# A change to a kernel

A Trainium2 kernel in raw Bass. Each change is traced through the code before it is run; then its result is given, and at the end why.

## The inputs

From the reference program:

~~~python
kernel_name = 'mk_vit_tower_d1_tok_img256_r4_f797e7'
~~~

The reference program's inputs, by name, type and shape:

~~~text
x: float32 [64, 1, 96, 96]
L0_tok_conv_w: float32 [4, 1, 2, 2]
L0_tok_conv_b: float32 [4]
L0_tok_wq: float32 [64, 64]
L0_tok_bq: float32 [64]
L0_tok_wk: float32 [64, 64]
L0_tok_bk: float32 [64]
L0_tok_wv: float32 [64, 64]
L0_tok_bv: float32 [64]
L0_tok_wo: float32 [64, 64]
L0_tok_bo: float32 [64]
L0_attn_nu_log: float32 [64]
L0_attn_theta_log: float32 [64]
L0_attn_gamma_log: float32 [64]
L0_attn_B_re: float32 [64, 64]
L0_attn_B_im: float32 [64, 64]
L0_attn_C_re: float32 [64, 64]
L0_attn_C_im: float32 [64, 64]
L0_ffn_ln1_w: float32 [64]
L0_ffn_ln2_w: float32 [64]
L0_ffn_wq: float32 [64, 64]
L0_ffn_wk: float32 [32, 64]
L0_ffn_wv: float32 [32, 64]
L0_ffn_wo: float32 [64, 64]
L0_ffn_router_w: float32 [8, 64]
L0_ffn_w1: float32 [8, 170, 64]
L0_ffn_w2: float32 [8, 64, 170]
L0_ffn_w3: float32 [8, 170, 64]
~~~

## The kernel

This version passes the check below. Parts that the changes do not touch are left out, as marked.

~~~python
import numpy as np
from contextlib import ExitStack
import concourse.bass as bass
from concourse import mybir
D = 64
S = 144
IMAGES = 64
SIDE = 96
PAIRS = 4
GROUPS = IMAGES // (2 * PAIRS)
ROUNDS = GROUPS // 2
W = PAIRS * S
HW = W // 2
HS = S // 2
QA = 128
QB = S - QA
BANDS = SIDE // 8
CH = 4
NH, NKV, HD = 4, 2, 16
HP = 32
NE, HID = 8, 170
UT = 128 // NE
TILES = -(-HID // UT)
EH = TILES * 128
CHUNKS = 3
CW = 2 * W // CHUNKS
QW = CW // 2
TC = 96
NTC = W // TC
C_ID, C_AVG, C_CEN, C_HM, C_ROPE, C_PRI, C_NEG = 0, 128, 256, 384, 392, 680, 688
C_DUP = C_NEG + S
C_END = C_DUP + 256
def constants():
# ... lines 34 to 44 left out
    c[:, C_ROPE:C_ROPE + S] = np.tile(np.cos(emb).T, (8, 1))
    c[:, C_ROPE + S:C_ROPE + 2 * S] = np.tile(np.sin(emb).T, (8, 1))
# ... lines 47 to 58 left out
NR = 14
(R_WQ, R_WK, R_WO, R_CRE, R_CIM, R_WQ2, R_WK2, R_WV2, R_WO2, R_WO3, R_RT, R_BRE, R_BIM, R_WV) = range(NR)
NV = 9
V_BQ, V_BK, V_BV, V_BO, V_NU, V_TH, V_GA, V_L1, V_L2 = range(NV)
V_CW, V_CB = NV, NV + 4 * CH
V_END = V_CB + CH
def lay_out(a):
# ... lines 66 to 84 left out
    for k, n in enumerate(("tok_bq", "tok_bk", "tok_bv", "tok_bo", "attn_nu_log", "attn_theta_log", "attn_gamma_log",
                           "ffn_ln1_w", "ffn_ln2_w")):
        v[:, k] = np.tile(a["L0_" + n], 2)
# ... lines 88 to 96 left out
def vit_tower(nc, x, small, vectors, up1, up3, down, consts, experts, out):
    fp32, bf16, f32r = mybir.dt.float32, mybir.dt.bfloat16, mybir.dt.float32r
    ALU, ACT, AX = mybir.AluOpType, mybir.ActivationFunctionType, mybir.AxisListType
    PI = float(np.pi)
    ctx = ExitStack()
    with ctx:
        def sb(name, shape, dt=fp32):
            return ctx.enter_context(nc.sbuf_tensor(name, shape, dt))
        class Count:
            def __init__(self, name, per):
                self.sem, self.per = ctx.enter_context(nc.semaphore(name)), per
            def at(self, r, n, st=0):
                return r * (2 * self.per) + st * self.per + n
        def one(name):
            return ctx.enter_context(nc.semaphore(name))
        cst = sb("cst", [128, C_END])
        ident = cst[:, C_ID:C_ID + 128]
# ... lines 114 to 119 left out
        wt = sb("wt", [128, NR - 1, 128])
# ... lines 121 to 136 left out
        rot_cos, rot_sin = sb("rot_cos", [128, S]), sb("rot_sin", [128, S])
        decay = sb("decay", [128, W])
        def both(name, shape, dt=fp32):
            return [sb(f"{name}{st}", shape, dt) for st in range(2)]
        NT = 2 * NTC
        HH = 5
        img = both("img", [TC, 768])
        y = both("y", [TC, CH, 192])
        t4 = both("t4", [128, 4, W])
        km = both("km", [128, 8, W])
# ... lines 147 to 152 left out
        k2 = both("k2", [128, W])
        vt = both("vt", [128, 2 * PAIRS, 128])
        pt = both("pt", [128, 4 * QA])
        ex = both("ex", [128, 2, 3, 4])
        rl, re, rk, rs1, rs2, rt = (both(n, [TC, NT, NE]) for n in ("rl", "re", "rk", "rs1", "rs2", "rt"))
        rm = both("rm", [TC, 6, NT])
        wtok = both("wtok", [TC, NT, 40])
        ot = both("ot", [TC, NTC, 128])
        wrow = both("wrow", [128, 2 * W], f32r)
        xs = both("xs", [128, 2 * W], f32r)
        sg = sb("sg", [128, 2, CW])
        tg = sb("tg", [128, 3, CW])
        hh = sb("hh", [128, HH, CW])
        wbs = sb("wbs", [128, 2, CW])
        zin = [t[:, 0:2] for t in km]
        z = [t[:, 2:4] for t in km]
        ab = [t[:, 4:6] for t in km]
        xn = [t[:, 6] for t in km]
        xf = [t[:, 7] for t in km]
        qf = [t[:, 2] for t in km]
# ... lines 173 to 177 left out
        pw = [(t[:, 0, 0:4 * QA], t[:, 3, 0:4 * QA]) for t in t4]
        qt = [t[:, 1, 0:4 * QA] for t in t4]
        on = [t[:, 2, 0:2 * S] for t in t4]
        kmf = [t[:, :, :].rearrange("q h w -> q (h w)") for t in km]
        up = [kmf[0][:, 0:EH], kmf[0][:, EH:2 * EH]]
        raw = kmf[1][:, 0:3 * 128].rearrange("q (a b) -> q a b", a=3)
        rot_t = kmf[1][:, 3 * 128:3 * 128 + S]
        sel_raw = kmf[1][:, 4 * 128 + S:5 * 128 + S]
        PS = ctx.enter_context(nc.psum_tensor("PS", [128, 8, 512], fp32))
# ... lines 187 to 194 left out
        s_q, s_k, s_v, s_qe, s_ke, s_ve = (Count(n, c) for n, c in (
            ("s_q", 1), ("s_k", 1), ("s_v", 1), ("s_qe", 1), ("s_ke", 2), ("s_ve", 1)))
        U1 = 2 * PAIRS
        (s_s1, s_m1, s_e1, s_i1, s_n1, s_t1, s_pt1, s_o1) = (
            Count(n, U1) for n in ("s_s1", "s_m1", "s_e1", "s_i1", "s_n1", "s_t1", "s_pt1", "s_o1"))
        s_h1 = Count("s_h1", PAIRS)
        norms = [{k: Count(f"s_{k}{n}", 1) for k in ("cen", "sq", "var", "ln", "inv", "rs", "nx")} for n in range(4)]
        s_b, s_rm, s_ra, s_sc = Count("s_b", 2), Count("s_rm", 4), Count("s_ra", 2), Count("s_sc", 2)
        s_rb, s_rc, s_y, s_h2 = Count("s_rb", 4), Count("s_rc", 2), Count("s_y", 1), Count("s_h2", 1)
        s_q2, s_k2, s_rp, s_rq, s_km = Count("s_q2", 1), Count("s_k2", 1), Count("s_rp", 4), Count("s_rq", 2), Count("s_km", 4)
        s_kd = Count("s_kd", 4)
        s_v2, s_v2e = Count("s_v2", 1), Count("s_v2e", 1)
        KINDS = 3
        U2 = PAIRS * KINDS
# ... lines 209 to 213 left out
        TOPK = 18
# ... lines 215 to 217 left out
        N = 2 * CHUNKS * TILES
# ... lines 219 to 222 left out
        def halves(st, k):
            return PS[:, 4 * st + k:4 * st + k + 2, 0:HW]
        def quads(ap):
            return ap.rearrange("q (a i s) -> q a i s", a=2, s=S)
        def psum_quads(st, k):
            return halves(st, k).rearrange("q a (i s) -> q a i s", s=S)
        def conv_rows(st, c):
            o = (c % 2) * S
            return PS[:, 4 * st + c // 2, o:o + S].rearrange("q (k i b) -> q k i b", k=3, i=PAIRS)
        def tokens(st, c):
            return xf[st].rearrange("q (i c b k) -> q c k i b", i=PAIRS, c=CH, k=3)[:, c]
        def first(ap):
            return ap.rearrange("q (i s) -> q i s", s=S)[:, :, 0:QA]
        def pair_up(ap):
            return ap.rearrange("q (a w) -> q a w", a=2)
        def per_token(t):
            return t.unsqueeze(1).unsqueeze(1).broadcast_to([128, 2, 2, S])
        def part(t, a):
            return t[:, a * HW:(a + 1) * HW]
        def last_kind(w):
            return 0 <= w < 2 * U2 and w // 2 % KINDS == KINDS - 1
        EARLY = 9
        WROW = 20
        LAG = 3
        WB = 8
        def on_pool(n):
            return n % 3 == 2
        def hidden(r, n):
            if on_pool(n):
                return s_hp.sem, s_hp.at(r, (n + 1) // 3)
            return s_hd.sem, s_hd.at(r, n + 1 - (n + 1) // 3)
# ... lines 254 to 260 left out
            def load(r, st):
                for p in range(2):
                    sp.dma_start(img[st][48 * p:48 * p + 48, :],
                                 xv[bass.ds(r * (2 * PAIRS * BANDS) + st * PAIRS * BANDS + p * half_rows, PAIRS * BANDS), :]
                                 ).then_inc(s_img[st], 16)
            def store(r, st):
                for p in range(2):
                    sp.dma_start(ov[bass.ds(r * (2 * W) + st * W + p * half_tok, W), :].rearrange("(c r) d -> r c d", r=TC),
                                 ot[st][:, :, 64 * p:64 * p + 64]).then_inc(s_out[st], 16)
# ... lines 270 to 295 left out
        def _(pool):
            nc.gpsimd.memset(eps[:, 0:1], 1e-5).then_inc(s_pset, 1)
            nc.gpsimd.memset(eps[:, 1:2], 1e-6).then_inc(s_pset, 1)
            for st in range(2):
                nc.gpsimd.memset(kbd[st][:, :, :, :], 0.0).then_inc(s_pk, 1)
            for st in range(2):
                nc.gpsimd.memset(ot[st][:, :, :], 0.0).then_inc(s_out[st], 1)
                nc.gpsimd.memset(wtok[st][:, :, :], 0.0).then_inc(s_pset, 1)
                nc.gpsimd.memset(wrow[st][:, :].bitcast(fp32), 0.0).then_inc(s_pset, 1)
            with pool.Fori(0, ROUNDS) as r:
                for st in range(2):
                    t = t4[st]
                    pool.wait_ge(s_rm.sem, s_rm.at(r, 2, st))
                    nc.gpsimd.tensor_tensor(zin[st][:, 0], t[:, 0], t[:, 1], ALU.add).then_inc(s_ra.sem, 1)
                    pool.wait_ge(s_rm.sem, s_rm.at(r, 4, st))
                    nc.gpsimd.tensor_tensor(zin[st][:, 1], t[:, 2], t[:, 3], ALU.subtract).then_inc(s_ra.sem, 1)
                for st in range(2):
                    t = t4[st]
                    pool.wait_ge(s_rb.sem, s_rb.at(r, 2, st))
                    nc.gpsimd.tensor_tensor(ab[st][:, 0], t[:, 0], t[:, 1], ALU.subtract).then_inc(s_rc.sem, 1)
                    pool.wait_ge(s_rb.sem, s_rb.at(r, 4, st))
                    nc.gpsimd.tensor_tensor(ab[st][:, 1], t[:, 2], t[:, 3], ALU.add).then_inc(s_rc.sem, 1)
                for n, dst in enumerate((q2, k2)):
                    for st in range(2):
                        t = t4[st]
                        pool.wait_ge(s_rp.sem, r * 8 + 4 * n + 2 * st + 2)
                        nc.gpsimd.tensor_tensor(dst[st][:, :], t[:, 2 * n], t[:, 2 * n + 1], ALU.add).then_inc(s_rq.sem, 1)
                hm = cst[:, C_HM:C_HM + 8].unsqueeze(1).unsqueeze(3).broadcast_to([128, PAIRS, 8, QB])
                for st in range(2):
                    pool.wait_ge(s_rq.sem, r * 4 + 2 + st + 1)
                    q = q2[st][:, :].rearrange("q (i s) -> q i s", s=S)[:, :, QA:].unsqueeze(2).broadcast_to([128, PAIRS, 8, QB])
                    nc.gpsimd.tensor_tensor(qt[st].rearrange("q (i h s) -> q i h s", i=PAIRS, h=8), q, hm, ALU.mult).then_inc(s_qt.sem, 1)
                for st in range(2):
                    pool.wait_ge(s_h3.sem, s_h3.at(r, 2 * PAIRS))
                    nc.gpsimd.tensor_tensor(h2[st][:, :], h2[st][:, :], h3[st][:, :], ALU.add).then_inc(s_h23.sem, 1)
                for n in range(2, N, 3):
                    c = n // TILES
                    pool.wait_ge(s_wbe.sem, s_wbe.at(r, c + 1))
                    pool.wait_ge(s_tg.sem, s_tg.at(r, n + 1))
                    if n >= HH:
                        pool.wait_ge(s_yo.sem, s_yo.at(r, n - HH + 1))
                    nc.gpsimd.tensor_tensor(hh[:, n % HH], tg[:, n % 3], wbs[:, c % 2], ALU.mult).then_inc(s_hp.sem, 1)
        @block.scalar
        def _(act):
            A = nc.scalar.activation
            chain = [0]
            def link(ins):
                chain[0] += 1
                ins.then_inc(s_ach, 1)
                act.wait_ge(s_ach, chain[0])
            def tap0(r, k):
                st, c = k // CH, k % CH
                if c == 0:
                    act.wait_ge(s_img[st], r * 32 + 32)
                A(y[st][:, c, :].rearrange("q (i j) -> q i j", i=4),
                  img[st][:, :].rearrange("q (i a j b) -> q i a j b", i=4, a=2, b=2)[:, :, 0, :, 0], ACT.Identity,
                  bias=cb[:, c:c + 1], scale=cw[:, 4 * c:4 * c + 1]).then_inc(s_cv0.sem, 1)
# ... lines 353 to 370 left out
            with act.Fori(0, ROUNDS) as r:
# ... lines 372 to 382 left out
                def attn1_exp(w):
                    st, u = w % 2, w // 2
                    b, p, e = PS[0:HS, 4 * st + u % 2], pw[st][u % 2], ex[st][0:HS, u % 2]
                    act.wait_ge(s_m1.sem, s_m1.at(r, w + 1))
                    if w >= 4:
                        act.wait_ge(s_t1.sem, s_t1.at(r, w - 3))
                        act.wait_ge(s_i1.sem, s_i1.at(r, w - 3))
                    for p_ in range(2):
                        t = slice(p_ * S, (p_ + 1) * S)
                        last = A(p[0:HS, t], b[:, t], ACT.Exp, bias=e[:, 0, p_:p_ + 1], accum_out=e[:, 1, p_:p_ + 1])
                    last.then_inc(s_e1.sem, 1)
                def attn1_out(w):
                    st = w % 2
                    act.wait_ge(s_t1.sem, s_t1.at(r, w + 1))
                    if w >= 2:
                        act.wait_ge(s_o1.sem, s_o1.at(r, w - 1))
                    A(pt[st][0:HS, 0:2 * S], PS[0:HS, 4 * st + 2, 0:2 * S], ACT.Copy).then_inc(s_pt1.sem, 1)
# ... lines 400 to 405 left out
                def norm(n, e):
# ... lines 407 to 414 left out
                    for st in range(2):
# ... lines 416 to 418 left out
                        if n == 1:
                            A(sq[st], rstd[st], ACT.Exp, scale=-1.0).then_inc(s["inv"].sem, 1)
                        A(rstd[st], rstd[st], ACT.Exp, scale=-0.5).then_inc(s["rs"].sem, 1)
                norm(0, 0)
                norm(1, 0)
                s = norms[2]
                for st in range(2):
                    act.wait_ge(s["sq"].sem, s["sq"].at(r, 1, st))
                    A(rms[st], sq[st], ACT.Ln, bias=eps[:, 1:2]).then_inc(s["ln"].sem, 1)
                    act.wait_ge(s["ln"].sem, s["ln"].at(r, 1, st))
                    A(rms[st], rms[st], ACT.Exp, scale=-0.5).then_inc(s["rs"].sem, 1)
                for st in range(2):
                    act.wait_ge(s_v2.sem, s_v2.at(r, 1, st))
                    A(vt[st][:, 0:PAIRS, :].rearrange("q i e -> q (i e)"), PS[:, 4 * st, :], ACT.Copy)
                    A(vt[st][0:QB, PAIRS:, :].rearrange("q i e -> q (i e)"), PS[0:QB, 4 * st + 1, :],
                      ACT.Copy).then_inc(s_v2e.sem, 1)
                for hf in range(2):
                    for st in range(2):
                        act.wait_ge(s_rq.sem, r * 4 + 2 + st + 1)
                        for h in (NH * hf, NH * hf + 1):
                            A(first(km[st][:, h]), first(k2[st][:, :]), ACT.Copy, scale=cst[:, C_HM + h:C_HM + h + 1]).then_inc(s_km.sem, 1)
                def attn2_exp(w):
                    st, u = w % 2, w // 2
                    b, p, e = PS[:, 4 * st + u % 2], pw[st][u % 2], ex[st][:, u % 2]
                    act.wait_ge(s_m2.sem, s_m2.at(r, w + 1))
                    if w >= 4:
                        act.wait_ge(s_t2.sem, s_t2.at(r, w - 3))
                        act.wait_ge(s_i2.sem, s_i2.at(r, w - 3))
                    if u % KINDS < 2:
                        for h in range(NH):
                            t = slice(h * QA, (h + 1) * QA)
                            last = A(p[:, t], b[:, t], ACT.Exp, bias=e[:, 0, h:h + 1], accum_out=e[:, 1, h:h + 1])
                    else:
                        last = A(p[:, 0:S], b[:, 0:S], ACT.Exp, bias=e[:, 0, 0:1], accum_out=e[:, 1, 0:1])
                    last.then_inc(s_e2.sem, 1)
                def attn2_out(w):
                    st, u = w % 2, w // 2
                    act.wait_ge(s_t2.sem, s_t2.at(r, w + 1))
                    if w >= 2:
                        act.wait_ge(s_o2.sem, s_o2.at(r, w - 1))
                    b = PS[:, 4 * st + 2]
                    if u % KINDS < 2:
                        A(pt[st][:, :], b, ACT.Copy).then_inc(s_pt2.sem, 1)
                    else:
                        A(pt[st][:, 0:QA], b[:, 0:QA], ACT.Copy)
                        A(pt[st][0:QB, QA:2 * QA], b[0:QB, QA:2 * QA], ACT.Copy).then_inc(s_pt2.sem, 1)
# ... lines 465 to 477 left out
                def weights_high(st, q):
                    act.wait_ge(s_wt.sem, s_wt.at(r, q + 1, st))
                    A(wrow[st][0:40, q * CW:(q + 1) * CW], PS[0:40, 5 if st else 4 + q, 0:CW], ACT.Copy).then_inc(s_wh.sem, 1)
                def weights_out(c):
                    act.wait_ge(s_wb.sem, s_wb.at(r, c + 1))
                    if c >= 2:
                        for n in (TILES * (c - 1) - 1, TILES * (c - 1) - 2, TILES * (c - 1) - 3):
                            act.wait_ge(*hidden(r, n))
                    A(wbs[:, c % 2], PS[:, 4, 0:CW], ACT.Copy).then_inc(s_wbe.sem, 1)
                def silu(n):
                    act.wait_ge(s_g.sem, s_g.at(r, n + 1))
                    if n >= 2:
                        act.wait_ge(s_tg.sem, s_tg.at(r, n - 1))
                    A(sg[:, n % 2], PS[:, n % 2, 0:CW], ACT.Silu).then_inc(s_sg.sem, 1)
# ... lines 492 to 512 left out
        def _(dve):
            V = nc.vector
            chain = [0]
            def link(ins):
                chain[0] += 1
                ins.then_inc(s_dch, 1)
                dve.wait_ge(s_dch, chain[0])
            def tap(r, k):
                st, t, c = k // (3 * CH), 1 + k % (3 * CH) // CH, k % CH
                if t == 1:
                    dve.wait_ge(s_cv0.sem, s_cv0.at(r, c + 1, st))
                else:
                    dve.wait_ge(s_cv.sem, s_cv.at(r, CH * (t - 2) + c + 1, st))
                iv = img[st][:, :].rearrange("q (i a j b) -> q i a j b", i=4, a=2, b=2)
                yc = y[st][:, c, :].rearrange("q (i j) -> q i j", i=4)
                V.scalar_tensor_tensor(out=yc, in0=iv[:, :, t // 2, :, t % 2], scalar=cw[:, 4 * c + t:4 * c + t + 1],
                                       in1=yc, op0=ALU.mult, op1=ALU.add).then_inc(s_cv.sem, 1)
# ... lines 530 to 582 left out
            with dve.Fori(0, ROUNDS) as r:
# ... lines 584 to 592 left out
                def attn1_max(w):
                    st, u = w % 2, w // 2
                    dve.wait_ge(s_s1.sem, s_s1.at(r, w + 1))
                    if w >= 4:
                        dve.wait_ge(s_e1.sem, s_e1.at(r, w - 3))
                    V.tensor_reduce(ex[st][0:HS, u % 2, 0, 0:2], PS[0:HS, 4 * st + u % 2, 0:2 * S].rearrange("q (p t) -> q p t", p=2),
                                    AX.X, ALU.max, negate=True).then_inc(s_m1.sem, 1)
                def attn1_weights(w):
                    st, u = w % 2, w // 2
                    e = ex[st][0:HS, u % 2]
                    v = pw[st][u % 2][0:HS, 0:2 * S].rearrange("q (p t) -> q p t", p=2)
                    dve.wait_ge(s_e1.sem, s_e1.at(r, w + 1))
                    V.reciprocal(e[:, 2, 0:2], e[:, 1, 0:2]).then_inc(s_i1.sem, 1)
                    dve.wait_ge(s_i1.sem, s_i1.at(r, w + 1))
                    V.tensor_tensor(v, v, e[:, 2, 0:2].unsqueeze(2).broadcast_to([HS, 2, S]), ALU.mult).then_inc(s_n1.sem, 1)
                def attn1_close(w):
                    st, i = w % 2, w // 4
                    dve.wait_ge(s_o1.sem, s_o1.at(r, w + 1))
                    V.tensor_scalar(h1[st][:, i * S:(i + 1) * S], PS[:, 4 * st + 3, 0:S], bvo[:, 0:1], None, ALU.add).then_inc(s_h1.sem, 1)
                attn1_max(0)
                attn1_max(1)
                for w in range(2 * U1 + 2):
                    if w < 2 * U1:
                        attn1_weights(w)
                    if w >= 2 and (w - 2) // 2 % 2:
                        attn1_close(w - 2)
                    if w + 2 < 2 * U1:
                        attn1_max(w + 2)
                def scale(n, dst):
                    s = norms[n]
                    for st in range(2):
                        dve.wait_ge(s["rs"].sem, s["rs"].at(r, 1, st))
                        src = halves(st, 0) if n < 2 else pair_up(h3[st][:, :])
                        V.tensor_tensor(pair_up(dst[st]), src, pair_up(rstd[st]), ALU.mult).then_inc(s["nx"].sem, 1)
                scale(0, xn)
                for st in range(2):
                    dve.wait_ge(s_b.sem, s_b.at(r, 2, st))
                    re_in, im_in = psum_quads(st, 0), psum_quads(st, 2)
                    for k, (v, c) in enumerate(((re_in, rot_cos), (im_in, rot_sin), (im_in, rot_cos), (re_in, rot_sin))):
                        V.tensor_tensor(quads(t4[st][:, k]), v, per_token(c[:, :]), ALU.mult).then_inc(s_rm.sem, 1)
                for st in range(2):
                    for k in range(2):
                        dve.wait_ge(s_ra.sem, s_ra.at(r, k + 1, st))
                        V.tensor_tensor_scan(z[st][:, k], decay[:, :], zin[st][:, k], 0.0, ALU.mult, ALU.add).then_inc(s_sc.sem, 1)
                    for k, (j, c) in enumerate(((0, rot_cos), (1, rot_sin), (0, rot_sin), (1, rot_cos))):
                        dve.wait_ge(s_sc.sem, s_sc.at(r, 2, st))
                        V.tensor_tensor(quads(t4[st][:, k]), quads(z[st][:, j]), per_token(c[:, :]), ALU.mult).then_inc(s_rb.sem, 1)
                for st in range(2):
                    dve.wait_ge(s_y.sem, s_y.at(r, 1, st))
                    V.tensor_tensor(pair_up(h2[st][:, :]), pair_up(h1[st][:, :]), halves(st, 0), ALU.add).then_inc(s_h2.sem, 1)
                for st in range(2):
                    s = norms[1]
# ... lines 645 to 653 left out
                for n, s in enumerate((s_q2, s_k2)):
                    for st in range(2):
                        dve.wait_ge(s.sem, s.at(r, 1, st))
                        for j, c in enumerate((rope_cos, rope_sin)):
                            V.tensor_tensor(quads(t4[st][:, 2 * n + j]), psum_quads(st, 2 * j), per_token(c), ALU.mult).then_inc(s_rp.sem, 1)
                for hf in range(2):
                    for st in range(2):
                        dve.wait_ge(s_rq.sem, r * 4 + 2 + st + 1)
                        for h in (NH * hf + 2, NH * hf + 3):
                            V.tensor_scalar(first(km[st][:, h]), first(k2[st][:, :]), cst[:, C_HM + h:C_HM + h + 1], None,
                                            ALU.mult).then_inc(s_kd.sem, 1)
                def attn2_max(w):
                    st, u = w % 2, w // 2
                    b, e = PS[:, 4 * st + u % 2], ex[st][:, u % 2]
                    dve.wait_ge(s_s2.sem, s_s2.at(r, w + 1))
                    if w >= 4:
                        dve.wait_ge(s_e2.sem, s_e2.at(r, w - 3))
                    if u % KINDS < 2:
                        V.tensor_reduce(e[:, 0, :], b.rearrange("q (h t) -> q h t", h=NH), AX.X, ALU.max, negate=True).then_inc(s_m2.sem, 1)
                    else:
                        V.tensor_reduce(e[:, 0, 0:1], b[:, 0:S], AX.X, ALU.max, negate=True).then_inc(s_m2.sem, 1)
                def attn2_weights(w):
                    st, u = w % 2, w // 2
                    p, e = pw[st][u % 2], ex[st][:, u % 2]
                    n = NH if u % KINDS < 2 else 1
                    dve.wait_ge(s_e2.sem, s_e2.at(r, w + 1))
                    V.reciprocal(e[:, 2, 0:n], e[:, 1, 0:n]).then_inc(s_i2.sem, 1)
                    dve.wait_ge(s_i2.sem, s_i2.at(r, w + 1))
                    if n > 1:
                        v = p.rearrange("q (h t) -> q h t", h=NH)
                        V.tensor_tensor(v, v, e[:, 2, :].unsqueeze(2).broadcast_to([128, NH, QA]), ALU.mult).then_inc(s_n2.sem, 1)
                    else:
                        V.tensor_scalar(p[:, 0:S], p[:, 0:S], e[:, 2, 0:1], None, ALU.mult).then_inc(s_n2.sem, 1)
                def attn2_values(w):
                    st, i = w % 2, w // 2 // KINDS
                    n = 2 * i + st
                    dve.wait_ge(s_o2.sem, s_o2.at(r, w + 1))
                    if i >= 1:
                        dve.wait_ge(s_at.sem, s_at.at(r, n - 1))
                    V.tensor_copy(on[st], PS[:, 4 * st + 3, 0:2 * S]).then_inc(s_on.sem, 1)
                def residual(w):
                    st, i = w % 2, w // 2 // KINDS
                    dve.wait_ge(s_at.sem, s_at.at(r, 2 * i + st + 1))
                    t = slice(i * S, (i + 1) * S)
                    V.tensor_tensor(h3[st][:, t], xl[st][:, t], PS[:, 4 * st + 3, 2 * S:3 * S], ALU.add).then_inc(s_h3.sem, 1)
                attn2_max(0)
                attn2_max(1)
                for w in range(2 * U2 + 3):
                    if w < 2 * U2:
                        attn2_weights(w)
                    if last_kind(w - 3):
                        residual(w - 3)
                    if w + 2 < 2 * U2:
                        attn2_max(w + 2)
                    if last_kind(w - 2):
                        attn2_values(w - 2)
                scale(3, flat)
                full = [TC, NT, NE]
                pri = cst[0:TC, C_PRI:C_PRI + NE].unsqueeze(1).broadcast_to(full)
                def route(st, j):
                    def wide(k):
                        return rm[st][:, k, :].unsqueeze(2).broadcast_to(full)
                    def before(st, j):
                        if j <= 2:
                            return r * 2 * TOPK + 2 * st + j
                        return r * 2 * TOPK + st * (TOPK - 2) + j + 2
# ... lines 720 to 779 left out
                def weights_low(st, q):
                    dve.wait_ge(s_wh.sem, s_wh.at(r, q + 1, st))
                    low = wrow[st][32:40, q * CW:(q + 1) * CW]
                    V.tensor_tensor(low, PS[32:40, 5 if st else 4 + q, 0:CW], low.bitcast(fp32), ALU.subtract).then_inc(s_wl.sem, 1)
                def finish(c):
                    st, q = c // CHUNKS, c % CHUNKS
                    t = slice(q * QW, (q + 1) * QW)
                    dve.wait_ge(s_yo.sem, s_yo.at(r, TILES * (c + 1)))
                    if c == 0:
                        dve.wait_ge(s_h23.sem, s_h23.at(r, 2))
                    V.tensor_tensor(h2[st][:, t], h2[st][:, t], PS[:, 6 + c % 2, 0:QW], ALU.add).then_inc(s_h4.sem, 1)
                def gate(n):
                    dve.wait_ge(s_sg.sem, s_sg.at(r, n + 1))
                    dve.wait_ge(s_u.sem, s_u.at(r, n + 1))
                    if n >= 3:
                        dve.wait_ge(*hidden(r, n - 3))
                    V.tensor_tensor(tg[:, n % 3], sg[:, n % 2], PS[:, 2 + n % 2, 0:CW], ALU.mult).then_inc(s_tg.sem, 1)
                def weigh(n):
                    c = n // TILES
                    dve.wait_ge(s_tg.sem, s_tg.at(r, n + 1))
                    dve.wait_ge(s_wbe.sem, s_wbe.at(r, c + 1))
                    if n >= HH:
                        dve.wait_ge(s_yo.sem, s_yo.at(r, n - HH + 1))
                    V.tensor_tensor(hh[:, n % HH], tg[:, n % 3], wbs[:, c % 2], ALU.mult).then_inc(s_hd.sem, 1)
# ... lines 804 to 823 left out
        def _(pe):
# ... lines 825 to 838 left out
            def product(st, k, w, src, sem):
                for a in range(2):
                    last = mm(PS[:, 4 * st + k + a, 0:HW], w, part(src, a), start=True, stop=True)
                if sem is not None:
                    last.then_inc(sem.sem, 1)
            with pe.Fori(0, ROUNDS) as r:
# ... lines 845 to 856 left out
                    pe.wait_ge(x_.sem, x_.at(r, CH))
                    product(st, 2, wt[:, R_WQ, :], xf[st], s_q)
                    product(st, 0, wt[:, R_WK, :], xf[st], s_k)
                for st in range(2):
                    pe.wait_ge(s_qe.sem, s_qe.at(r, 1, st))
                    for n in range(2 * PAIRS):
                        last = mm(PS[0:HS, 4 * st + 2 + n // 4, (n % 4) * 128:(n % 4 + 1) * 128], xf[st][:, n * HS:(n + 1) * HS],
                                  wvo[:, :], start=True, stop=True)
                    last.then_inc(s_v.sem, 1)
                def score1(w):
                    st, u = w % 2, w // 2
                    if u == 0:
                        pe.wait_ge(s_ke.sem, s_ke.at(r, 2, st))
                    if u >= 2:
                        pe.wait_ge(s_e1.sem, s_e1.at(r, w - 3))
                    mm(PS[0:HS, 4 * st + u % 2, 0:2 * S], qf[st][:, u * HS:(u + 1) * HS],
                       kbd[st][:, u // 2].rearrange("q p t -> q (p t)"), start=True, stop=True).then_inc(s_s1.sem, 1)
                def turn1(w):
                    st, u = w % 2, w // 2
                    if u == 0:
                        pe.wait_ge(s_ve.sem, s_ve.at(r, 1, st))
                    pe.wait_ge(s_n1.sem, s_n1.at(r, w + 1))
                    if w >= 2:
                        pe.wait_ge(s_pt1.sem, s_pt1.at(r, w - 1))
                    for k in range(4):
                        last = nc.tensor.transpose(PS[0:HS, 4 * st + 2, k * HS:(k + 1) * HS],
                                                   pw[st][u % 2][0:HS, k * HS:(k + 1) * HS], ident[0:HS, 0:HS])
                    last.then_inc(s_t1.sem, 1)
                def value1(w):
                    st, u = w % 2, w // 2
                    i, j = u // 2, u % 2
                    pe.wait_ge(s_pt1.sem, s_pt1.at(r, w + 1))
                    if j == 0 and i >= 1:
                        pe.wait_ge(s_h1.sem, s_h1.at(r, 2 * (i - 1) + st + 1))
                    for th in range(2):
                        for p in range(2):
                            k = 2 * p + th
                            last = mm(PS[64 * p:64 * p + 64, 4 * st + 3, j * HS:(j + 1) * HS], vt[st][0:HS, 2 * i + th, 64 * p:64 * p + 64],
                                      pt[st][0:HS, k * HS:(k + 1) * HS], start=(th == 0), stop=(th == 1))
                    last.then_inc(s_o1.sem, 1)
                for w in range(4):
                    score1(w)
                for w in range(2 * U1 + 1):
                    if w < 2 * U1:
                        turn1(w)
                    if w + 4 < 2 * U1:
                        score1(w + 4)
                    if w >= 1:
                        value1(w - 1)
                def centred(n, src, ready):
                    for st in range(2):
                        pe.wait_ge(ready.sem, ready.at(r, 2 * PAIRS - 1 + st) if n == 0 else ready.at(r, 1, st))
                        product(st, 0, centre, src[st][:, :], norms[n]["cen"])
                def var(n):
                    s = norms[n]
                    for st in range(2):
                        pe.wait_ge(s["sq"].sem, s["sq"].at(r, 1, st))
                        product(st, 2, avg, sq[st], s["var"])
# ... lines 915 to 918 left out
                    product(st, 0, wt[:, R_BRE, :], xn[st], s_b)
                    product(st, 2, wt[:, R_BIM, :], xn[st], s_b)
                for st in range(2):
                    pe.wait_ge(s_rc.sem, s_rc.at(r, 2, st))
                    for a in range(2):
                        mm(PS[:, 4 * st + a, 0:HW], wt[:, R_CRE, :], part(ab[st][:, 0], a), start=True, stop=False)
                        last = mm(PS[:, 4 * st + a, 0:HW], wt[:, R_CIM, :], part(ab[st][:, 1], a), start=False, stop=True)
                    last.then_inc(s_y.sem, 1)
                centred(1, h2, s_h2)
                var(1)
# ... lines 929 to 932 left out
                for st in range(2):
                    pe.wait_ge(s_rp.sem, r * 8 + 2 * st + 2)
                    product(st, 0, wt[:, R_WK2, :], xr[st], None)
                    product(st, 2, k_rot[:, :], xr[st], s_k2)
                for st in range(2):
                    pe.wait_ge(s_rp.sem, r * 8 + 4 + 2 * st + 2)
                    for n, (t0, t1) in enumerate(((0, QA), (QA, S))):
                        for i in range(PAIRS):
# ... lines 941 to 943 left out
                def score2(w):
                    st, u = w % 2, w // 2
                    i, kind = u // KINDS, u % KINDS
                    b = PS[:, 4 * st + u % 2]
                    if u == 0:
                        pe.wait_ge(s_v2e.sem, s_v2e.at(r, 1, st))
                    if u < 2:
                        pe.wait_ge(s_km.sem, s_km.at(r, 2 * (2 * u + st) + 2))
                        pe.wait_ge(s_kd.sem, s_kd.at(r, 2 * (2 * u + st) + 2))
                    if u >= 2:
                        pe.wait_ge(s_e2.sem, s_e2.at(r, w - 3))
                    if u == 2:
                        pe.wait_ge(s_qt.sem, s_qt.at(r, 1, st))
                    if kind < 2:
                        mm(b, q2[st][:, i * S:i * S + QA], km[st][:, NH * kind:NH * (kind + 1), i * S:i * S + QA], start=True, stop=False)
                        mm(b, ident_b[:, :], neg_b[:, 0:QA].unsqueeze(1).broadcast_to([128, NH, QA]), start=False,
                           stop=True).then_inc(s_s2.sem, 1)
                    else:
                        mm(b[:, 0:S], qt[st][:, i * QA:(i + 1) * QA], k2[st][:, i * S:(i + 1) * S], start=True, stop=False)
                        mm(b[:, QA:S], ident_b[:, :], neg_b[:, QA:S], start=False, stop=True).then_inc(s_s2.sem, 1)
                def turn2(w):
                    st, u = w % 2, w // 2
                    b, p = PS[:, 4 * st + 2], pw[st][u % 2]
                    pe.wait_ge(s_n2.sem, s_n2.at(r, w + 1))
                    if w >= 2:
                        pe.wait_ge(s_pt2.sem, s_pt2.at(r, w - 1))
                    if u % KINDS < 2:
                        for h in range(NH):
                            last = nc.tensor.transpose(b[:, h * QA:(h + 1) * QA], p[:, h * QA:(h + 1) * QA], ident)
                    else:
                        nc.tensor.transpose(b[:, 0:QA], p[:, 0:QA], ident)
                        last = nc.tensor.transpose(b[0:QB, QA:2 * QA], p[:, QA:S], ident)
                    last.then_inc(s_t2.sem, 1)
                def value2(w):
                    st, u = w % 2, w // 2
                    i, kind = u // KINDS, u % KINDS
                    b = PS[:, 4 * st + 3, 0:2 * S].rearrange("q (r s) -> q r s", r=2)
                    pe.wait_ge(s_pt2.sem, s_pt2.at(r, w + 1))
                    if kind == 0 and i >= 1:
                        pe.wait_ge(s_h3.sem, s_h3.at(r, 2 * (i - 1) + st + 1))
                    for p in range(2):
                        for kv in range(NKV):
                            e = slice(64 * p + HP * kv, 64 * p + HP * kv + HP)
                            if kind == p:
                                last = mm(b[e, :, 0:QA], vt[st][:, i, e], pt[st][:, 2 * QA * kv:2 * QA * (kv + 1)], start=True, stop=True)
                            elif kind == 2:
                                o = 2 * QB * (2 * p + kv)
                                mm(b[e, :, QA:S], vt[st][:, i, e], pt[st][:, o:o + 2 * QB], start=True, stop=False)
                                last = mm(b[e, :, QA:S], vt[st][0:QB, PAIRS + i, e], pt[st][0:QB, QA + o:QA + o + 2 * QB],
                                          start=False, stop=True)
                    last.then_inc(s_o2.sem, 1)
                def project2(w):
                    st, i = w % 2, w // 2 // KINDS
                    pe.wait_ge(s_on.sem, s_on.at(r, 2 * i + st + 1))
                    for j, k in enumerate((R_WO2, R_WO3)):
                        last = mm(PS[:, 4 * st + 3, 2 * S:3 * S], wt[:, k, :], on[st][:, j * S:(j + 1) * S], start=(j == 0),
                                  stop=(j == 1))
                    last.then_inc(s_at.sem, 1)
                for w in range(4):
                    score2(w)
                for w in range(2 * U2 + 2):
                    if w < 2 * U2:
                        turn2(w)
                    if w + 4 < 2 * U2:
                        score2(w + 4)
                    if 1 <= w <= 2 * U2:
                        value2(w - 1)
                    if last_kind(w - 2):
                        project2(w - 2)
                var(3)
                for st in range(2):
                    pe.wait_ge(norms[3]["nx"].sem, norms[3]["nx"].at(r, 1, st))
# ... lines 1016 to 1024 left out
                def weights_rows(st, q):
                    pe.wait_ge(s_wk.sem, s_wk.at(r, 2, st))
                    if st and q:
                        pe.wait_ge(s_wl.sem, s_wl.at(r, q, st))
                    for p in range(2):
                        for c in range(2):
                            o = p * QW + c * TC
                            last = mm(PS[0:40, 5 if st else 4 + q, o:o + TC], wtok[st][:, (2 * q + c) * 2 + p, :],
                                      ident[0:TC, 0:TC], start=True, stop=True)
                    last.then_inc(s_wt.sem, 1)
                def broadcast(c):
                    st, q = c // CHUNKS, c % CHUNKS
                    pe.wait_ge(s_wl.sem, s_wl.at(r, q + 1, st))
                    if c:
                        pe.wait_ge(s_wbe.sem, s_wbe.at(r, c))
                    mm(PS[:, 4, 0:CW], sel[:, :], wrow[st][:, q * CW:(q + 1) * CW], start=True, stop=True).then_inc(s_wb.sem, 1)
                def first_products(n):
                    c, k = n // TILES, n % TILES
# ... lines 1043 to 1047 left out
                    mm(g, w1h[:, e], xs[st][:, t], start=True, stop=False)
                    mm(g, w1l[:, e], xs[st][:, t], start=False, stop=True).then_inc(s_g.sem, 1)
                    if n >= 2:
                        pe.wait_ge(s_tg.sem, s_tg.at(r, n - 1))
                    mm(u, w3h[:, e], xs[st][:, t], start=True, stop=False)
                    mm(u, w3l[:, e], xs[st][:, t], start=False, stop=True).then_inc(s_u.sem, 1)
                def second_products(n):
                    c, k = n // TILES, n % TILES
                    pe.wait_ge(*hidden(r, n))
                    if k == 0 and c >= 2:
                        pe.wait_ge(s_h4.sem, s_h4.at(r, c - 1))
                    for p in range(2):
                        last = mm(PS[64 * p:64 * p + 64, 6 + c % 2, 0:QW], w2t[:, k, :], hh[:, n % HH, p * QW:(p + 1) * QW],
                                  start=(k == 0), stop=(k == TILES - 1))
                    last.then_inc(s_yo.sem, 1)
# ... lines 1063 to 1085 left out
_INS = ["x", "L0_tok_conv_w", "L0_tok_conv_b", "L0_tok_wq", "L0_tok_bq", "L0_tok_wk", "L0_tok_bk", "L0_tok_wv", "L0_tok_bv",
# ... lines 1087 to 1089 left out
def kernel(**inputs):
# ... lines 1091 to 1099 left out
    for name, a in [("x", inputs["x"]), *packed, ("consts", c), ("experts", s)]:
        a = _np.ascontiguousarray(a)
        arrays[f"in_{name}_dram"] = a
        args.append(nc.dram_tensor(f"in_{name}_dram", a.shape, _mybir.dt.from_np(a.dtype), kind="ExternalInput").ap())
    args.append(nc.dram_tensor("out_0_dram", (IMAGES, S, D), _mybir.dt.float32, kind="ExternalOutput").ap())
# ... lines 1105 to 1108 left out
~~~

## The check

Each version is built for the chip and then run in the instruction-level simulator with its race detector on. The run must end, and the outputs must be finite and agree with the reference within bounds. A version can fail by a data race, a semaphore race, a deadlock, NaN or inf, wrong values, a read of memory that it has not written, or a refusal by the build. The simulator fills memory that was never written with NaN and refuses most reads of bytes that still belong to an earlier tile.

## Change 1, to the kernel above

~~~diff
--- before.py
+++ after.py
@@ -166,7 +166,6 @@
         wbs = sb("wbs", [128, 2, CW])
         zin = [t[:, 0:2] for t in km]
         z = [t[:, 2:4] for t in km]
-        ab = [t[:, 4:6] for t in km]
         xn = [t[:, 6] for t in km]
         xf = [t[:, 7] for t in km]
         qf = [t[:, 2] for t in km]
@@ -200,9 +199,10 @@
         s_h1 = Count("s_h1", PAIRS)
         norms = [{k: Count(f"s_{k}{n}", 1) for k in ("cen", "sq", "var", "ln", "inv", "rs", "nx")} for n in range(4)]
         s_b, s_rm, s_ra, s_sc = Count("s_b", 2), Count("s_rm", 4), Count("s_ra", 2), Count("s_sc", 2)
-        s_rb, s_rc, s_y, s_h2 = Count("s_rb", 4), Count("s_rc", 2), Count("s_y", 1), Count("s_h2", 1)
-        s_q2, s_k2, s_rp, s_rq, s_km = Count("s_q2", 1), Count("s_k2", 1), Count("s_rp", 4), Count("s_rq", 2), Count("s_km", 4)
-        s_kd = Count("s_kd", 4)
+        s_rb, s_rc, s_rd = Count("s_rb", 2), one("s_rc"), one("s_rd")
+        s_y, s_h2 = Count("s_y", 1), Count("s_h2", 1)
+        s_q2, s_k2, s_rp, s_rq, s_km = Count("s_q2", 1), Count("s_k2", 1), Count("s_rp", 4), Count("s_rq", 2), Count("s_km", 2)
+        s_kd = Count("s_kd", 6)
         s_v2, s_v2e = Count("s_v2", 1), Count("s_v2e", 1)
         KINDS = 3
         U2 = PAIRS * KINDS
@@ -224,6 +224,8 @@
             return PS[:, 4 * st + k:4 * st + k + 2, 0:HW]
         def quads(ap):
             return ap.rearrange("q (a i s) -> q a i s", a=2, s=S)
+        def pairs(ap):
+            return ap.rearrange("q (i s) -> q i s", s=S)
         def psum_quads(st, k):
             return halves(st, k).rearrange("q a (i s) -> q a i s", s=S)
         def conv_rows(st, c):
@@ -309,12 +311,10 @@
                     nc.gpsimd.tensor_tensor(zin[st][:, 0], t[:, 0], t[:, 1], ALU.add).then_inc(s_ra.sem, 1)
                     pool.wait_ge(s_rm.sem, s_rm.at(r, 4, st))
                     nc.gpsimd.tensor_tensor(zin[st][:, 1], t[:, 2], t[:, 3], ALU.subtract).then_inc(s_ra.sem, 1)
-                for st in range(2):
-                    t = t4[st]
-                    pool.wait_ge(s_rb.sem, s_rb.at(r, 2, st))
-                    nc.gpsimd.tensor_tensor(ab[st][:, 0], t[:, 0], t[:, 1], ALU.subtract).then_inc(s_rc.sem, 1)
-                    pool.wait_ge(s_rb.sem, s_rb.at(r, 4, st))
-                    nc.gpsimd.tensor_tensor(ab[st][:, 1], t[:, 2], t[:, 3], ALU.add).then_inc(s_rc.sem, 1)
+                for n, (st, k, j, c) in enumerate(((0, 2, 0, rot_sin), (0, 3, 1, rot_cos), (1, 2, 0, rot_sin))):
+                    pool.wait_ge(s_sc.sem, s_sc.at(r, j + 1, st))
+                    pool.wait_ge(s_ra.sem, s_ra.at(r, 2, st))
+                    nc.gpsimd.tensor_tensor(quads(t4[st][:, k]), quads(z[st][:, j]), per_token(c[:, :]), ALU.mult).then_inc(s_rc, 1)
                 for n, dst in enumerate((q2, k2)):
                     for st in range(2):
                         t = t4[st]
@@ -435,8 +435,8 @@
                 for hf in range(2):
                     for st in range(2):
                         act.wait_ge(s_rq.sem, r * 4 + 2 + st + 1)
-                        for h in (NH * hf, NH * hf + 1):
-                            A(first(km[st][:, h]), first(k2[st][:, :]), ACT.Copy, scale=cst[:, C_HM + h:C_HM + h + 1]).then_inc(s_km.sem, 1)
+                        h = NH * hf
+                        A(first(km[st][:, h]), first(k2[st][:, :]), ACT.Copy, scale=cst[:, C_HM + h:C_HM + h + 1]).then_inc(s_km.sem, 1)
                 def attn2_exp(w):
                     st, u = w % 2, w // 2
                     b, p, e = PS[:, 4 * st + u % 2], pw[st][u % 2], ex[st][:, u % 2]
@@ -611,11 +611,11 @@
                     V.tensor_scalar(h1[st][:, i * S:(i + 1) * S], PS[:, 4 * st + 3, 0:S], bvo[:, 0:1], None, ALU.add).then_inc(s_h1.sem, 1)
                 attn1_max(0)
                 attn1_max(1)
-                for w in range(2 * U1 + 2):
+                for w in range(2 * U1 + 3):
                     if w < 2 * U1:
                         attn1_weights(w)
-                    if w >= 2 and (w - 2) // 2 % 2:
-                        attn1_close(w - 2)
+                    if w >= 3 and (w - 3) // 2 % 2:
+                        attn1_close(w - 3)
                     if w + 2 < 2 * U1:
                         attn1_max(w + 2)
                 def scale(n, dst):
@@ -634,9 +634,12 @@
                     for k in range(2):
                         dve.wait_ge(s_ra.sem, s_ra.at(r, k + 1, st))
                         V.tensor_tensor_scan(z[st][:, k], decay[:, :], zin[st][:, k], 0.0, ALU.mult, ALU.add).then_inc(s_sc.sem, 1)
-                    for k, (j, c) in enumerate(((0, rot_cos), (1, rot_sin), (0, rot_sin), (1, rot_cos))):
-                        dve.wait_ge(s_sc.sem, s_sc.at(r, 2, st))
-                        V.tensor_tensor(quads(t4[st][:, k]), quads(z[st][:, j]), per_token(c[:, :]), ALU.mult).then_inc(s_rb.sem, 1)
+                    dve.wait_ge(s_sc.sem, s_sc.at(r, 2, st))
+                    V.tensor_tensor(quads(t4[st][:, 0]), quads(z[st][:, 0]), per_token(rot_cos[:, :]), ALU.mult).then_inc(s_rb.sem, 1)
+                    V.scalar_tensor_tensor(out=pairs(t4[st][:, 1]), in0=pairs(z[st][:, 1]), scalar=-1.0,
+                                           in1=rot_sin[:, :].unsqueeze(1).broadcast_to([128, PAIRS, S]),
+                                           op0=ALU.mult, op1=ALU.mult).then_inc(s_rb.sem, 1)
+                V.tensor_tensor(quads(t4[1][:, 3]), quads(z[1][:, 1]), per_token(rot_cos[:, :]), ALU.mult).then_inc(s_rd, 1)
                 for st in range(2):
                     dve.wait_ge(s_y.sem, s_y.at(r, 1, st))
                     V.tensor_tensor(pair_up(h2[st][:, :]), pair_up(h1[st][:, :]), halves(st, 0), ALU.add).then_inc(s_h2.sem, 1)
@@ -659,7 +662,7 @@
                 for hf in range(2):
                     for st in range(2):
                         dve.wait_ge(s_rq.sem, r * 4 + 2 + st + 1)
-                        for h in (NH * hf + 2, NH * hf + 3):
+                        for h in range(NH * hf + 1, NH * hf + NH):
                             V.tensor_scalar(first(km[st][:, h]), first(k2[st][:, :]), cst[:, C_HM + h:C_HM + h + 1], None,
                                             ALU.mult).then_inc(s_kd.sem, 1)
                 def attn2_max(w):
@@ -698,15 +701,15 @@
                     V.tensor_tensor(h3[st][:, t], xl[st][:, t], PS[:, 4 * st + 3, 2 * S:3 * S], ALU.add).then_inc(s_h3.sem, 1)
                 attn2_max(0)
                 attn2_max(1)
-                for w in range(2 * U2 + 3):
+                for w in range(2 * U2 + 4):
                     if w < 2 * U2:
                         attn2_weights(w)
-                    if last_kind(w - 3):
-                        residual(w - 3)
+                    if last_kind(w - 4):
+                        residual(w - 4)
                     if w + 2 < 2 * U2:
                         attn2_max(w + 2)
-                    if last_kind(w - 2):
-                        attn2_values(w - 2)
+                    if last_kind(w - 3):
+                        attn2_values(w - 3)
                 scale(3, flat)
                 full = [TC, NT, NE]
                 pri = cst[0:TC, C_PRI:C_PRI + NE].unsqueeze(1).broadcast_to(full)
@@ -857,7 +860,7 @@
                     pe.wait_ge(x_.sem, x_.at(r, CH))
                     product(st, 2, wt[:, R_WQ, :], xf[st], s_q)
                     product(st, 0, wt[:, R_WK, :], xf[st], s_k)
-                for st in range(2):
+                def values_in1(st):
                     pe.wait_ge(s_qe.sem, s_qe.at(r, 1, st))
                     for n in range(2 * PAIRS):
                         last = mm(PS[0:HS, 4 * st + 2 + n // 4, (n % 4) * 128:(n % 4 + 1) * 128], xf[st][:, n * HS:(n + 1) * HS],
@@ -894,15 +897,19 @@
                             last = mm(PS[64 * p:64 * p + 64, 4 * st + 3, j * HS:(j + 1) * HS], vt[st][0:HS, 2 * i + th, 64 * p:64 * p + 64],
                                       pt[st][0:HS, k * HS:(k + 1) * HS], start=(th == 0), stop=(th == 1))
                     last.then_inc(s_o1.sem, 1)
-                for w in range(4):
-                    score1(w)
-                for w in range(2 * U1 + 1):
+                values_in1(0)
+                score1(0)
+                score1(1)
+                values_in1(1)
+                score1(2)
+                score1(3)
+                for w in range(2 * U1 + 2):
                     if w < 2 * U1:
                         turn1(w)
                     if w + 4 < 2 * U1:
                         score1(w + 4)
-                    if w >= 1:
-                        value1(w - 1)
+                    if w >= 2:
+                        value1(w - 2)
                 def centred(n, src, ready):
                     for st in range(2):
                         pe.wait_ge(ready.sem, ready.at(r, 2 * PAIRS - 1 + st) if n == 0 else ready.at(r, 1, st))
@@ -919,10 +926,16 @@
                     product(st, 0, wt[:, R_BRE, :], xn[st], s_b)
                     product(st, 2, wt[:, R_BIM, :], xn[st], s_b)
                 for st in range(2):
-                    pe.wait_ge(s_rc.sem, s_rc.at(r, 2, st))
-                    for a in range(2):
-                        mm(PS[:, 4 * st + a, 0:HW], wt[:, R_CRE, :], part(ab[st][:, 0], a), start=True, stop=False)
-                        last = mm(PS[:, 4 * st + a, 0:HW], wt[:, R_CIM, :], part(ab[st][:, 1], a), start=False, stop=True)
+                    for k in range(4):
+                        if k < 2:
+                            pe.wait_ge(s_rb.sem, s_rb.at(r, k + 1, st))
+                        elif st == 1 and k == 3:
+                            pe.wait_ge(s_rd, r + 1)
+                        else:
+                            pe.wait_ge(s_rc, r * 3 + 2 * st + k - 1)
+                        for a in range(2):
+                            last = mm(PS[:, 4 * st + a, 0:HW], wt[:, R_CRE if k < 2 else R_CIM, :], part(t4[st][:, k], a),
+                                      start=(k == 0), stop=(k == 3))
                     last.then_inc(s_y.sem, 1)
                 centred(1, h2, s_h2)
                 var(1)
@@ -948,8 +961,8 @@
                     if u == 0:
                         pe.wait_ge(s_v2e.sem, s_v2e.at(r, 1, st))
                     if u < 2:
-                        pe.wait_ge(s_km.sem, s_km.at(r, 2 * (2 * u + st) + 2))
-                        pe.wait_ge(s_kd.sem, s_kd.at(r, 2 * (2 * u + st) + 2))
+                        pe.wait_ge(s_km.sem, s_km.at(r, 2 * u + st + 1))
+                        pe.wait_ge(s_kd.sem, s_kd.at(r, 3 * (2 * u + st + 1)))
                     if u >= 2:
                         pe.wait_ge(s_e2.sem, s_e2.at(r, w - 3))
                     if u == 2:
@@ -1001,15 +1014,15 @@
                     last.then_inc(s_at.sem, 1)
                 for w in range(4):
                     score2(w)
-                for w in range(2 * U2 + 2):
+                for w in range(2 * U2 + 3):
                     if w < 2 * U2:
                         turn2(w)
                     if w + 4 < 2 * U2:
                         score2(w + 4)
-                    if 1 <= w <= 2 * U2:
-                        value2(w - 1)
-                    if last_kind(w - 2):
-                        project2(w - 2)
+                    if 2 <= w < 2 * U2 + 2:
+                        value2(w - 2)
+                    if last_kind(w - 3):
+                        project2(w - 3)
                 var(3)
                 for st in range(2):
                     pe.wait_ge(norms[3]["nx"].sem, norms[3]["nx"].at(r, 1, st))
@@ -1029,8 +1042,8 @@
                     for p in range(2):
                         for c in range(2):
                             o = p * QW + c * TC
-                            last = mm(PS[0:40, 5 if st else 4 + q, o:o + TC], wtok[st][:, (2 * q + c) * 2 + p, :],
-                                      ident[0:TC, 0:TC], start=True, stop=True)
+                            last = nc.tensor.transpose(PS[0:40, 5 if st else 4 + q, o:o + TC], wtok[st][:, (2 * q + c) * 2 + p, :],
+                                                       ident[0:TC, 0:TC])
                     last.then_inc(s_wt.sem, 1)
                 def broadcast(c):
                     st, q = c // CHUNKS, c % CHUNKS
~~~

### Trace

1. Hunks in order.
 - `ab` (km rows 4:6) goes.
 - `s_rb` drops to 2 per set. `s_rc` becomes a plain semaphore and `s_rd` is new. `s_km` is 2 per set, `s_kd` 6.
 - `pairs` is a new view.
 - Pool: the two `ab` ops per set become three products into `t4[0][2]`, `t4[0][3]`, `t4[1][2]`.
 - ACT: one `km` head per (hf, st) instead of two.
 - DVE: `attn1_close` one trip later; rotation products split with a negated one; `s_rd` product; three `km` heads; residual and `attn2_values` one trip later.
 - PE: `values_in1` interleaved with scores; `value1`, `value2`, `project2` one trip later; y product reads `t4` in four accumulating terms; score2 wait counts; `weights_rows` uses transpose into banks 4 to 6.

2. Algebra of the y product. Before: CRE·(z0·cos − z1·sin) + CIM·(z0·sin + z1·cos). After: k=0 is z0·cos. k=1 has `scalar=-1.0` with mult, mult, giving −z1·sin; both use R_CRE. k=2 is z0·sin and k=3 is z1·cos, both under R_CIM. The sums are equal. `start=(k == 0)`, `stop=(k == 3)` run per bank 4st+a, and the two interleaved groups sit in different banks. The Trainium skill's PSUM page says `first_mm` clears only the bank it writes, so neither group clears the other's bits.

3. Operands. `pairs(z[st][:, 1])` is [128,4,144], `rot_sin` unsqueezed and broadcast is [128,4,144], and `pairs(t4[st][:, 1])` agrees. Both SBUF inputs start at partition 0, so no quadrant mismatch arises. Pool's products are SBUF only, with shape [128,2,2,144]. Pool has not read `rot_cos` or `rot_sin` before: is it ordered after their set-up? It waits on `s_sc`, which DVE raises after its own `s_rm` products from those tables, so the tables precede it.

4. Pool's writes to `t4`. For (0,2,0): `s_sc.at(r,1,0)` = 4r+1, so the scan of z0 is complete; the second scan touches only row 1 of `z` and `zin`. `s_ra.at(r,2,0)` = 4r+2 means Pool's own read of `t[:,2]`, `t[:,3]` for `zin` row 1 has completed. DVE's earlier writes there were waited for through `s_rm`. For (0,3,1): 4r+2 on `s_sc`, so z1 is complete. For (1,2,0): 4r+3 on `s_sc`, 4r+4 on `s_ra`. Every source is finished and every old reader is gone.

5. DVE's writes. Rows 0 and 1 were read by Pool's first `zin` op; DVE waited `s_ra` for k=0 and 1 before the scans. It then waits `s_sc.at(r,2,st)` before reading z, which closes the same-engine read after write that the VectorE page warns of. `t4[1][3]` was read by Pool's second `zin` op for st=1, covered by 4r+4 on `s_ra`. This product and Pool's concurrent (1,2) touch different rows.

6. PE waits, round 0. `s_rb`: st=0 waits 1, 2; st=1 waits 3, 4; DVE raises 4. `s_rc`: st=0 k=2 gives 1, k=3 gives 2; st=1 k=2 gives 0+2+2−1 = 3. `s_rd` waits 1. Round 1: `s_rc` 4, 5, 6; `s_rd` 2. Each semaphore has one incrementing engine, so no wait can be met by the wrong producer. Could PE overwrite bank 4st while DVE still reads `re_in`? The first `s_rb` follows the `s_ra` waits, whose Pool ops waited for all four `s_rm` products. The bank is free.

7. Reuse of `z` and `t4`. Pool now reads z (km rows 2, 3), which DVE later overwrites as heads 2, 3; PE now reads `t4`, which rope products overwrite. DVE waits `s_y` for both sets first, and PE raises `s_y` only after `s_rb`, `s_rc` and `s_rd`. Both reuses are ordered. With `ab` gone, rows 4, 5 are written only as heads, after `s_rq` of the same round.

8. Key heads. ACT does h=0, 4 and DVE 1,2,3 and 5,6,7: all eight once. ACT raises 4 per round, and `at` advances 2·2 = 4. DVE raises 12, and `at` advances 12. PE for u=0, st=0 waits 1 and 3; u=1, st=1 waits 4 and 12. These match the order hf then st.

9. First attention. PE trips 0..17 give `value1` 0..15; DVE trips 0..18 give closes of 2,3,6,7,10,11,14,15. `value1(4)` at PE trip 6 waits `s_h1` 1, from `attn1_close(2)` at DVE trip 5, which needs `value1(2)` at PE trip 4 and `attn1_exp(5)`. `score1(5)` was issued at PE trip 1. `attn1_out(6)` waits `value1(4)`, yet PE trip 6 before it needs only `s_pt1` 5, from `attn1_out(4)`. No cycle. `pt` is held by the `s_o1` wait, bank 4st+2 by `s_pt1`, and bank 4st+3 by `s_h1`.

10. Interleaved `values_in1`. `score1(1)` now waits `s_ke` of st=1 before `values_in1(1)` is issued. Would the producer of that `s_ke` sit behind a wait on `s_v` of st=1? Those ACT and DVE lines are left out; nothing printed ties them that way. Written banks are 4st+2, 4st+3 for values and 4st, 4st+1 for scores, so no bank is shared; `turn1` still waits `s_ve` per set before banks 4st+2, 4st+3 are reused.

11. Second attention, U2=12. PE trips 0..26: `value2` 0..23, `project2` last at w−3=23. DVE trips 0..27: values to 23, residual to 23. Middle: `value2(6)` at PE trip 8 waits residual(4), at DVE trip 8. That residual needs `project2(4)` at PE trip 7, which needs `attn2_values(4)` at DVE trip 7, which needs `value2(4)` at PE trip 6. `attn2_weights(8)` ahead of the residual needs `score2(8)` from PE trip 4. Does `attn2_out` close a loop? `attn2_out(8)` waits `value2(6)`, whose chain needs exps up to 8 and outs up to 6. All dependencies point backwards. Bank 4st+3 is not rewritten until the residual has read it.

12. `weights_rows`: `wtok` [96,40] transposed with `ident[0:96,0:96]` into [40,96] fp32 is what the matmul with identity produced. Input and output are fp32 and the columns are disjoint with nothing accumulated, so bit clearing per transpose keeps the data.

13. Weighing. The riskiest new access is Pool's read of z and write of `t4` beside DVE, closed by `pool.wait_ge(s_sc.sem, s_sc.at(r, j + 1, st))` with the `s_ra` wait, and downstream by PE's `s_rc` waits before `s_y`. The remaining doubt is the unseen evacuation order behind `s_ke` in step 10. A pass is the forecast.

Verdict before the run: it passes the check (chance of passing: 87 in 100).

### Result

The version failed with a data race.

~~~text
RaceCondition: Single-core race (core 0)
READ(km1) without proper synchronization with prior op WRITE(km1) which is Activation instruction #25, but this READ is only synchronized with Activation instructions through #24.
Prior Instruction I-478 : ACT Activation wait:S[s_q]>=R[Activation_tmp_475] out=[dt.float32@km1_set+1152:[[4608, 128], [1, 576]]] in=[dt.float32@PS_set+3072:[[4096, 128], [512, 2], [1, 288]], dt.float32@bq8_set:[[1, 128], [1, 1]], 0.125, 0] func=ActivationFunctionType.Identity  update:S[s_qe]++1
Current Instruction I-3239 :  PE Matmult wait:S[s_ke]>=R[PE_tmp_3209] out=[dt.float32@PS_set+2048:[[4096, 72], [1, 288]]] in=[dt.float32@kbd1_set:[[1152, 128], [1, 288]], dt.float32@km1_set+1152:[[4608, 128], [1, 72]]] start_tensor_calc=True stop_tensor_calc=True tile_size=(128, 128) tile_position=(0, 0)  update:S[s_s1]++1
~~~

## Trying a fix

The message names a write of km1 by ACT (`ACT.Identity`, update `s_qe`, instruction #25) and a PE matmul that waits on `s_ke`, reads 72 columns of km1 from offset 1152 and updates `s_s1`. Offset 1152 is 2·576, row 2, so this is `qf[1]` in `score1(1)`. That wait covers ACT only through #24. Before the change, the loop over both sets waited `s_qe` for each set before any score. Splitting it into `values_in1` put `score1(1)` ahead of `values_in1(1)`, so only set 0's `s_qe` has been waited for. Step 10 asked about `s_ke` and missed this lost cover. A repair must order set 1's query evacuation before `score1(1)`. The wait placed at `u == 0` in `score1` guards the reader and keeps the interleaving; `score1(3)` follows it on PE.

~~~diff
--- before.py
+++ after.py
@@ -870,4 +870,5 @@
                     st, u = w % 2, w // 2
                     if u == 0:
+                        pe.wait_ge(s_qe.sem, s_qe.at(r, 1, st))
                         pe.wait_ge(s_ke.sem, s_ke.at(r, 2, st))
                     if u >= 2:
~~~

For set 1, `s_qe.at(r, 1, 1)` is 2r + 2, the count raised by the ACT write named in the message. The read of `qf[1]` then follows it. The Q product is already issued, and the former order waited for the same count before every score, so a new deadlock is unlikely. For set 0 the wait repeats one already met. A second fault in the untested later hunks remains the main risk; their printed waits recount correctly. Chance of passing: 86 in 100.

The patched version passed the check.

The pass confirms that the ordering now satisfies the race detector and that no second fault shows in this run; the patched version was not run on a chip, and no hunk is proven alone. The patch cures the fault and gives up only `score1(1)` running before set 1's query evacuation. "That wait covers ACT only through #24" is too narrow: the message speaks of the READ's synchronisation. The wait could also stand before the call `score1(1)`. The ACT lines that raise `s_qe` are left out: that 2r + 2 covers set 1's write rests on the update shown in the message and on the pass.

## Why change 1 failed

The deciding rule is that a wait on one semaphore orders a read only after writes that come before the increments it counted. The message applies it, and the Trainium skill's architecture page agrees: engines run independently, and unsynchronised access to one memory is a real hazard. A chip could read the bytes that row 2 of `km1` held before the evacuation; whether it would was not run.

The trace in hindsight. Step 10 went wrong by what it left out, though these words of it hold: "nothing printed ties them that way. Written banks are 4st+2, 4st+3 for values and 4st, 4st+1 for scores, so no bank is shared". It asked about a cycle and about written PSUM banks, and never traced the SBUF operand `qf[1]` to its writer.

The printed code showed it: `values_in1(st)` carries the wait on `s_qe`, `score1` had none, and the new order issues `score1(1)` before `values_in1(1)`.

Step 13 called the unseen evacuation order behind `s_ke` the remaining doubt, but pointed back to step 10, where it was a question of a hang and not of an operand. It also named Pool's reads of z as part of the riskiest new access, though the moved score reads carried the fault.

Two smaller slips did not decide the run. Step 7's "rows 4, 5 are written only as heads" is more than the printed lines show: `up[1]` covers columns 1408 to 2816 of `kmf[0]`, and so part of row 4 of `km[0]`, and the lines that use `up` are left out. Step 9's "needs only `s_pt1` 5" passes over the wait of `turn1(6)` for `s_n1` 7 and that of `score1(10)` for `s_e1` 7 in the same trip; the patched run ended with both in place.

To carry over. When a block that waits on a semaphore is split, moved later on its engine or dropped, list every operand of the instructions that lose its cover, and find for each a wait, direct or through a chain of other waits, or for the engine's own accesses an explicit drain, that is passed only after that operand's write and, where the instruction overwrites the operand, after its earlier readers.
